# Merging the lookup and row-transpose PSUM banks into one ring of three, with a single fill numbering and one read counter

A Trainium2 kernel in raw Bass, reviewed for correctness before it was run.

## The reference

~~~python
import numpy as np
import jax
import jax.numpy as jnp
def _softmax(x, axis=-1):
    return jax.nn.softmax(x, axis=axis)
def _gelu(x):
    return jax.nn.gelu(x, approximate=True)
def _silu(x):
    return jax.nn.silu(x)
def _sigmoid(x):
    return jax.nn.sigmoid(x)
def _layernorm(x, axis=-1, eps=1e-05):
    m = jnp.mean(x, axis=axis, keepdims=True)
    v = jnp.var(x, axis=axis, keepdims=True)
    return (x - m) / jnp.sqrt(v + eps)
def _scatter_add(tgt, idx, src, axis=0):
    return tgt.at[idx].add(src)
def _segment_sum(src, seg, n):
    return jax.ops.segment_sum(src, seg, n)
kernel_name = 'mk_dlrm_tower_d1_rec_r8_5cd529'
def setup_inputs(seed: int=0):
    np.random.seed(seed)
    _w = jnp.asarray
    def _rec_inputs():
        import jax
        import jax.numpy as jnp
        _tk = jax.random.key(seed)
        ids = jnp.stack([jax.random.randint(jax.random.fold_in(_tk, 200 + f), (2048,), 0, v, jnp.int32) for f, v in enumerate([12500, 1250, 1250, 12500, 125000, 1250, 1250, 12500, 12500, 12500, 1000, 12500, 12500, 1000, 1250, 12500, 1250, 1000, 1250, 1000, 1250, 1000, 1250, 1000, 1000, 1250])], axis=1)
        tbl_0 = 0.05 * jax.random.normal(jax.random.fold_in(_tk, 500 + 0), (12500, 128), jnp.float32)
        tbl_1 = 0.05 * jax.random.normal(jax.random.fold_in(_tk, 500 + 1), (1250, 128), jnp.float32)
        tbl_2 = 0.05 * jax.random.normal(jax.random.fold_in(_tk, 500 + 2), (1250, 128), jnp.float32)
        tbl_3 = 0.05 * jax.random.normal(jax.random.fold_in(_tk, 500 + 3), (12500, 128), jnp.float32)
        tbl_4 = 0.05 * jax.random.normal(jax.random.fold_in(_tk, 500 + 4), (125000, 128), jnp.float32)
        tbl_5 = 0.05 * jax.random.normal(jax.random.fold_in(_tk, 500 + 5), (1250, 128), jnp.float32)
        tbl_6 = 0.05 * jax.random.normal(jax.random.fold_in(_tk, 500 + 6), (1250, 128), jnp.float32)
        tbl_7 = 0.05 * jax.random.normal(jax.random.fold_in(_tk, 500 + 7), (12500, 128), jnp.float32)
        tbl_8 = 0.05 * jax.random.normal(jax.random.fold_in(_tk, 500 + 8), (12500, 128), jnp.float32)
        tbl_9 = 0.05 * jax.random.normal(jax.random.fold_in(_tk, 500 + 9), (12500, 128), jnp.float32)
        tbl_10 = 0.05 * jax.random.normal(jax.random.fold_in(_tk, 500 + 10), (1000, 128), jnp.float32)
        tbl_11 = 0.05 * jax.random.normal(jax.random.fold_in(_tk, 500 + 11), (12500, 128), jnp.float32)
        tbl_12 = 0.05 * jax.random.normal(jax.random.fold_in(_tk, 500 + 12), (12500, 128), jnp.float32)
        tbl_13 = 0.05 * jax.random.normal(jax.random.fold_in(_tk, 500 + 13), (1000, 128), jnp.float32)
        tbl_14 = 0.05 * jax.random.normal(jax.random.fold_in(_tk, 500 + 14), (1250, 128), jnp.float32)
        tbl_15 = 0.05 * jax.random.normal(jax.random.fold_in(_tk, 500 + 15), (12500, 128), jnp.float32)
        tbl_16 = 0.05 * jax.random.normal(jax.random.fold_in(_tk, 500 + 16), (1250, 128), jnp.float32)
        tbl_17 = 0.05 * jax.random.normal(jax.random.fold_in(_tk, 500 + 17), (1000, 128), jnp.float32)
        tbl_18 = 0.05 * jax.random.normal(jax.random.fold_in(_tk, 500 + 18), (1250, 128), jnp.float32)
        tbl_19 = 0.05 * jax.random.normal(jax.random.fold_in(_tk, 500 + 19), (1000, 128), jnp.float32)
        tbl_20 = 0.05 * jax.random.normal(jax.random.fold_in(_tk, 500 + 20), (1250, 128), jnp.float32)
        tbl_21 = 0.05 * jax.random.normal(jax.random.fold_in(_tk, 500 + 21), (1000, 128), jnp.float32)
        tbl_22 = 0.05 * jax.random.normal(jax.random.fold_in(_tk, 500 + 22), (1250, 128), jnp.float32)
        tbl_23 = 0.05 * jax.random.normal(jax.random.fold_in(_tk, 500 + 23), (1000, 128), jnp.float32)
        tbl_24 = 0.05 * jax.random.normal(jax.random.fold_in(_tk, 500 + 24), (1000, 128), jnp.float32)
        tbl_25 = 0.05 * jax.random.normal(jax.random.fold_in(_tk, 500 + 25), (1250, 128), jnp.float32)
        _rk = jax.random.fold_in(_tk, 7)
        r_dense_features = -0.000520686 + 1.00062 * jax.random.normal(jax.random.fold_in(_rk, 101), (2048, 128), jnp.float32)
        W_top1 = 0.0405887 * jax.random.normal(jax.random.fold_in(_tk, 801), (607, 512), jnp.float32)
        W_top2 = 0.0441942 * jax.random.normal(jax.random.fold_in(_tk, 802), (512, 256), jnp.float32)
        W_top3 = 0.0625 * jax.random.normal(jax.random.fold_in(_tk, 803), (256, 1), jnp.float32)
        b_top1 = jnp.zeros((512,), jnp.float32)
        b_top2 = jnp.zeros((256,), jnp.float32)
        return (r_dense_features, ids, tbl_0, tbl_1, tbl_2, tbl_3, tbl_4, tbl_5, tbl_6, tbl_7, tbl_8, tbl_9, tbl_10, tbl_11, tbl_12, tbl_13, tbl_14, tbl_15, tbl_16, tbl_17, tbl_18, tbl_19, tbl_20, tbl_21, tbl_22, tbl_23, tbl_24, tbl_25, W_top1, b_top1, W_top2, b_top2, W_top3)
    r_dense_features, ids, tbl_0, tbl_1, tbl_2, tbl_3, tbl_4, tbl_5, tbl_6, tbl_7, tbl_8, tbl_9, tbl_10, tbl_11, tbl_12, tbl_13, tbl_14, tbl_15, tbl_16, tbl_17, tbl_18, tbl_19, tbl_20, tbl_21, tbl_22, tbl_23, tbl_24, tbl_25, W_top1, b_top1, W_top2, b_top2, W_top3 = _rec_inputs()
    def _L0_rec_setup():
        import jax, jax.numpy as jnp
        import numpy as np
        F = 26
        key = jax.random.key(seed)
        k1, k2 = jax.random.split(key)
        B, D = (2048, 128)
        dense_features = jax.random.normal(k1, (B, D), dtype=jnp.float32)
        sparse_features = jax.random.normal(k2, (B, F, D), dtype=jnp.float32)
        return {'dense_features': dense_features, 'sparse_features': sparse_features}
    _L0_rec_all = _L0_rec_setup()
    _L0_rec_in = {k: v for k, v in _L0_rec_all.items() if k in ()}
    del _L0_rec_all
    return {'r_dense_features': r_dense_features, 'ids': ids, 'tbl_0': tbl_0, 'tbl_1': tbl_1, 'tbl_2': tbl_2, 'tbl_3': tbl_3, 'tbl_4': tbl_4, 'tbl_5': tbl_5, 'tbl_6': tbl_6, 'tbl_7': tbl_7, 'tbl_8': tbl_8, 'tbl_9': tbl_9, 'tbl_10': tbl_10, 'tbl_11': tbl_11, 'tbl_12': tbl_12, 'tbl_13': tbl_13, 'tbl_14': tbl_14, 'tbl_15': tbl_15, 'tbl_16': tbl_16, 'tbl_17': tbl_17, 'tbl_18': tbl_18, 'tbl_19': tbl_19, 'tbl_20': tbl_20, 'tbl_21': tbl_21, 'tbl_22': tbl_22, 'tbl_23': tbl_23, 'tbl_24': tbl_24, 'tbl_25': tbl_25, 'W_top1': W_top1, 'b_top1': b_top1, 'W_top2': W_top2, 'b_top2': b_top2, 'W_top3': W_top3}
def reference(r_dense_features, ids, tbl_0, tbl_1, tbl_2, tbl_3, tbl_4, tbl_5, tbl_6, tbl_7, tbl_8, tbl_9, tbl_10, tbl_11, tbl_12, tbl_13, tbl_14, tbl_15, tbl_16, tbl_17, tbl_18, tbl_19, tbl_20, tbl_21, tbl_22, tbl_23, tbl_24, tbl_25, W_top1, b_top1, W_top2, b_top2, W_top3):
    import jax
    import jax.numpy as jnp
    def _L0_rec_ref(dense_features, sparse_features):
        import jax, jax.numpy as jnp
        import numpy as np
        F = 26
        B, D = dense_features.shape
        combined = jnp.concatenate((dense_features[:, None, :], sparse_features), axis=1)
        interactions = jnp.einsum('bfd,bgd->bfg', combined, combined)
        iu, ju = jnp.triu_indices(F + 1, k=1)
        interactions_flat = interactions[:, iu, ju]
        return jnp.concatenate((dense_features, interactions_flat), axis=1)
    e = jnp.stack([tbl_0[ids[:, 0]], tbl_1[ids[:, 1]], tbl_2[ids[:, 2]], tbl_3[ids[:, 3]], tbl_4[ids[:, 4]], tbl_5[ids[:, 5]], tbl_6[ids[:, 6]], tbl_7[ids[:, 7]], tbl_8[ids[:, 8]], tbl_9[ids[:, 9]], tbl_10[ids[:, 10]], tbl_11[ids[:, 11]], tbl_12[ids[:, 12]], tbl_13[ids[:, 13]], tbl_14[ids[:, 14]], tbl_15[ids[:, 15]], tbl_16[ids[:, 16]], tbl_17[ids[:, 17]], tbl_18[ids[:, 18]], tbl_19[ids[:, 19]], tbl_20[ids[:, 20]], tbl_21[ids[:, 21]], tbl_22[ids[:, 22]], tbl_23[ids[:, 23]], tbl_24[ids[:, 24]], tbl_25[ids[:, 25]]], axis=1)
    z = _L0_rec_ref(r_dense_features, e)
    z = z.reshape(z.shape[0], -1)
    h = jnp.concatenate([z, r_dense_features], axis=1)
    h = jnp.maximum(h @ W_top1 + b_top1, 0.0)
    h = jnp.maximum(h @ W_top2 + b_top2, 0.0)
    y = h @ W_top3
    return y
_drawn_inputs = setup_inputs
def setup_inputs(seed=0):
    import zlib
    import numpy as np
    out = dict(_drawn_inputs(seed))
    spreads = {'b_top1': (0.0, 0.1), 'b_top2': (0.0, 0.1)}
    factors = {}
    for name, (base, spread) in spreads.items():
        noise = np.random.default_rng([zlib.crc32(name.encode()), seed]).standard_normal(out[name].shape)
        drawn = base * np.exp(spread * noise) if base else spread * noise
        out[name] = jnp.asarray(drawn.astype(out[name].dtype))
    for name, factor in factors.items():
        out[name] = (out[name] * factor).astype(out[name].dtype)
    return out
~~~

## The kernel before

This version passed the check below.

~~~python
import numpy as np
import concourse.bass as bass
from concourse import mybir
from contextlib import ExitStack
F32 = mybir.dt.float32
F32R = mybir.dt.float32r
I32 = mybir.dt.int32
ALU = mybir.AluOpType
ACT = mybir.ActivationFunctionType
P = 128
D = 128
BATCH = 2048
TILES = BATCH // P
LAST = TILES - 1
JT = 2
BLOCKS = TILES // JT
BS = JT * P
N_TABLES = 26
SMALL = (10, 13, 17, 19, 21, 23, 24, 25)
SMALL_ROWS = (1000,) * 7 + (1250,)
LARGE = tuple(f for f in range(N_TABLES) if f not in SMALL)
CP = 125
CH = tuple(r // CP for r in SMALL_ROWS)
CH_AT = tuple(sum(CH[:k]) for k in range(len(CH)))
MAX_CH = max(CH)
NS, NG = len(SMALL), len(LARGE)
SLOTS = 1 + NS + NG
ORDER = (0,) + tuple(1 + f for f in SMALL) + tuple(1 + f for f in LARGE)
LOOKUPS = BLOCKS * NS
GS = 4
GROUPS = P // GS
BANK = 512
SEGS = 4
SEG_GROUPS = GROUPS // SEGS
BANK_GROUPS = 4
SEG_BANKS = SEG_GROUPS // BANK_GROUPS
W = P // GS
FT = P * W
OWN = (GS - 1) * W + SLOTS
FEAT_TILES = 4
TB = 4
CHUNK = tuple((g, min(TB, NG - g)) for g in range(0, NG, TB))
NC = len(CHUNK)
SLOTS_OF_ROWS = 6
TURNS_AT = ((0,), (1,), (2,), tuple(range(3, NC)))
PAIRS = SLOTS * (SLOTS - 1) // 2
DELTAS = PAIRS // SLOTS
XW = SLOTS + DELTAS
PC = 3
PR = PAIRS // PC
H1, H2 = 512, 256
N1, N2 = H1 // P, H2 // P
WHOLE_FIRST = (1, 3, 5, 7)
WANTED = 8
DENSE = 4
def lookup_at(t, s):
    u = SEGS * (t % 2) + s
    return (t // 2 + 1) * NS + u if u < NS and t // 2 + 1 < BLOCKS else None
def arrivals(q):
    return sum(16 * CHUNK[i % NC][1] for i in range(q % SLOTS_OF_ROWS, q + 1, SLOTS_OF_ROWS))
def tower_program(nc, gather_ids, small_ids, dense_cols, dense_rows, small_tables, large_tables,
                  w_pairs, w_dense, w_dense2, w2, w3, b1, b2, y):
    ctx = ExitStack()
    with ctx:
        def sb(name, shape, dt=F32):
            return ctx.enter_context(nc.sbuf_tensor(name, shape, dt))
        def sem(name):
            return ctx.enter_context(nc.semaphore(name))
        rows = sb("rows", [P, SLOTS_OF_ROWS, TB * D])
        feats = sb("feats", [P, FEAT_TILES * FT])
        onehot = [sb(f"onehot{i}", [CP, MAX_CH, BS], F32R) for i in range(2)]
        table_hi = sb("table_hi", [CP, sum(CH) * D], F32R)
        table_lo = sb("table_lo", [CP, sum(CH) * D], F32R)
        wanted = [sb(f"wanted{i}", [P, BS], I32) for i in range(WANTED)]
        row_no_i = sb("row_no_i", [CP, sum(sorted(set(CH)))], I32)
        row_no = sb("row_no", [CP, sum(sorted(set(CH)))])
        one = sb("one", [CP, 1])
        ids = sb("ids", [P, TILES, NG], I32)
        ident = sb("ident", [P, P])
        diag = [sb(f"diag{i}", [P, GROUPS * SLOTS]) for i in range(2)]
        table = sb("table", [P, W * XW])
        pairs = sb("pairs", [P, PAIRS])
        pairs_t = sb("pairs_t", [PR, PC * P])
        dense = [sb(f"dense{i}", [P, P]) for i in range(DENSE)]
        w1_sb = sb("w1_sb", [P, (PC + 1) * H1])
        w_add = sb("w_add", [P, H1])
        w2_sb = sb("w2_sb", [P, N1 * H2])
        w3_sb = sb("w3_sb", [P, N2])
        b1_sb = sb("b1_sb", [P, N1])
        b2_sb = sb("b2_sb", [P, N2])
        h1 = sb("h1", [P, N1 * P])
        h2 = sb("h2", [P, N2 * P])
        y_sb = sb("y_sb", [1, 2 * P])
        turn = [ctx.enter_context(nc.psum_tensor(f"turn{i}", [P, BANK], F32)) for i in range(2)]
        prod = [ctx.enter_context(nc.psum_tensor(f"prod{i}", [P, SEG_BANKS * BANK], F32)) for i in range(2)]
        look = ctx.enter_context(nc.psum_tensor("look", [P, BANK], F32))
        mlp = ctx.enter_context(nc.psum_tensor("mlp", [P, BANK], F32))
        ids_first_in = sem("ids_first_in")
        ids_rest_in = sem("ids_rest_in")
        gathered = [sem(f"gathered{i}") for i in range(SLOTS_OF_ROWS)]
        wanted_in = [sem(f"wanted_in{i}") for i in range(WANTED)]
        raw_in = [sem(f"raw_in{i}") for i in range(NS)]
        dense_in = [sem(f"dense_in{i}") for i in range(DENSE)]
        w_dense_in = sem("w_dense_in")
        w_in = sem("w_in")
        w1_ready = sem("w1_ready")
        ident_zero = sem("ident_zero")
        ident_ready = sem("ident_ready")
        row_no_made = sem("row_no_made")
        one_made = sem("one_made")
        diag_ready = sem("diag_ready")
        row_no_ready = sem("row_no_ready")
        pads_ready = sem("pads_ready")
        hi_ready = [sem(f"hi_ready{i}") for i in range(NS)]
        lo_ready = [sem(f"lo_ready{i}") for i in range(NS)]
        onehot_ready = sem("onehot_ready")
        look_full = sem("look_full")
        look_read = sem("look_read")
        turn_full = sem("turn_full")
        turn_read = sem("turn_read")
        dense_placed = sem("dense_placed")
        prod_full = sem("prod_full")
        prod_read = sem("prod_read")
        table_made = sem("table_made")
        table_wrapped = sem("table_wrapped")
        pairs_made = sem("pairs_made")
        pairs_turned = sem("pairs_turned")
        pairs_t_ready = sem("pairs_t_ready")
        l1_full = sem("l1_full")
        h1_ready = sem("h1_ready")
        l2_full = sem("l2_full")
        h2_ready = sem("h2_ready")
        l3_full = sem("l3_full")
        y_ready = sem("y_ready")
        y_stored = [sem(f"y_stored{i}") for i in range(2)]
        tail_l1_full = sem("tail_l1_full")
        tail_h1_ready = [sem(f"tail_h1_ready{i}") for i in range(2)]
        tail_l2_full = sem("tail_l2_full")
        tail_h2_ready = [sem(f"tail_h2_ready{i}") for i in range(2)]
        def slots_of(t):
            return feats[:, t % FEAT_TILES * FT:(t % FEAT_TILES + 1) * FT].rearrange("d (b w) -> d w b", w=W)
        def raw_table(k):
            if CH[k] == MAX_CH:
                return table[0:CP, 0:CH[k] * D]
            return feats[0:CP, 2 * FT + k * CH[k] * D:2 * FT + (k + 1) * CH[k] * D]
        def part_of(part, k):
            return part[:, CH_AT[k] * D:(CH_AT[k] + CH[k]) * D]
        def row_nos_at(h):
            return sum(x for x in set(CH) if x < h)
        def tail_bank(n):
            return prod[n // SEG_BANKS][:, (n % SEG_BANKS) * BANK:(n % SEG_BANKS) * BANK + P]
        def look_bank(v):
            return mlp if v < NS and v % 2 else look
        block = ctx.enter_context(nc.Block())
        @block.sync
        def _(sp):
            def load_wanted(v):
                if v >= WANTED:
                    sp.wait_ge(onehot_ready, v - WANTED + 1)
                sp.dma_start(wanted[v % WANTED][:, :],
                             small_ids[v // NS:v // NS + 1, v % NS, :].broadcast_to([P, BS]))\
                    .then_inc(wanted_in[v % WANTED], 16)
            def load_table(k):
                src = small_tables[k].rearrange("(p c) d -> p (c d)", c=CH[k])
                for a, b in ((0, 112), (112, CP)):
                    sp.dma_start(raw_table(k)[a:b, :], src[a:b, :]).then_inc(raw_in[k], 16)
            def load_dense(t):
                if t >= DENSE:
                    sp.wait_ge(l1_full, t - DENSE + 1)
                sp.dma_start(dense[t % DENSE][:, :], dense_rows[t]).then_inc(dense_in[t % DENSE], 16)
            def store_result(t):
                sp.wait_ge(y_ready, t + 1)
                sp.dma_start(y[t:t + 1, :], y_sb[:, (t % 2) * P:(t % 2 + 1) * P]).then_inc(y_stored[t % 2], 16)
            for k in range(NS):
                load_wanted(k)
                load_table(k)
                if k == 3:
                    load_dense(0)
            sp.dma_start(w1_sb[:, PC * H1:], w_dense).then_inc(w_dense_in, 16)
            sp.dma_start(w_add[:, :], w_dense2).then_inc(w_dense_in, 16)
            for v in range(NS, NS + WANTED - 1):
                load_wanted(v)
            load_dense(1)
            sp.dma_start(w1_sb[0:PR, 0:PC * H1].rearrange("p (c n) -> p c n", c=PC),
                         w_pairs.rearrange("c p n -> p c n")).then_inc(w_in, 16)
            sp.dma_start(w2_sb[:, :].rearrange("p (c n) -> p c n", c=N1),
                         w2.rearrange("(c p) n -> p c n", c=N1)).then_inc(w_in, 16)
            sp.dma_start(w3_sb[:, :], w3).then_inc(w_in, 16)
            sp.dma_start(b1_sb[:, :], b1).then_inc(w_in, 16)
            sp.dma_start(b2_sb[:, :], b2).then_inc(w_in, 16)
            for t in range(TILES):
                for s in range(SEGS):
                    v = lookup_at(t, s)
                    if v is not None and v + WANTED - 1 < LOOKUPS:
                        load_wanted(v + WANTED - 1)
                    if s == 1 and t + 2 < TILES:
                        load_dense(t + 2)
                    if s == 1 and t >= 2:
                        store_result(t - 2)
            store_result(TILES - 2)
            store_result(TILES - 1)
            for i in range(2):
                sp.wait_ge(y_stored[i], 16 * TILES // 2)
        @block.gpsimd
        def _(gp):
            for h in sorted(set(CH)):
                gp.iota(row_no_i[:, row_nos_at(h):row_nos_at(h) + h], pattern=[[1, h]], base=0, channel_multiplier=h)\
                    .then_inc(row_no_made, 1)
            gp.memset(ident[:, :], 0.0).then_inc(ident_zero, 1)
            gp.wait_ge(ident_zero, 1)
            gp.affine_select(out=ident[:, :], in_=ident[:, :], compare_op=ALU.not_equal, fill=1.0,
                             base=0, pattern=[[-1, P]], channel_multiplier=1).then_inc(ident_ready, 1)
            gp.wait_ge(ids_first_in, 16)
            for t in range(TILES):
                if t == 1:
                    gp.wait_ge(ids_rest_in, 16)
                for k, (g, m) in enumerate(CHUNK):
                    q = NC * t + k
                    if q >= SLOTS_OF_ROWS:
                        gp.wait_ge(turn_full, q - SLOTS_OF_ROWS + 1)
                    for f in range(m):
                        gp.indirect_dma_start(rows[:, q % SLOTS_OF_ROWS, f * D:(f + 1) * D], None, large_tables[g + f],
                                              bass.IndirectOffsetOnAxis(ap=ids[:, t, g + f:g + f + 1], axis=0))\
                            .then_inc(gathered[q % SLOTS_OF_ROWS], 16)
        @block.scalar
        def _(act):
            def round_table(k):
                act.wait_ge(raw_in[k], 32)
                nc.scalar.activation(part_of(table_hi, k), raw_table(k), ACT.Copy).then_inc(hi_ready[k], 1)
            def empty_lookup(v):
                act.wait_ge(look_full, v + 1)
                if v == NS:
                    act.wait_ge(pads_ready, FEAT_TILES)
                at = v // NS % 2 * JT * FT
                nc.scalar.activation(feats[:, at:at + JT * FT].rearrange("d (b w) -> d w b", w=W)[:, 1 + v % NS, :],
                                     look_bank(v)[:, 0:BS], ACT.Copy)\
                    .then_inc(look_read, 1)
            def empty_turn(t, k):
                q, (g, m) = NC * t + k, CHUNK[k]
                act.wait_ge(turn_full, q + 1)
                nc.scalar.activation(slots_of(t)[:, 1 + NS + g:1 + NS + g + m, :],
                                     turn[q % 2][:, 0:m * P].rearrange("d (f b) -> d f b", f=m), ACT.Copy)\
                    .then_inc(turn_read, 1)
            def place_dense(t):
                act.wait_ge(dense_in[t % DENSE], 16 * (t // DENSE + 1))
                nc.scalar.activation(slots_of(t)[:, 0, :].rearrange("d (n s) -> d n s", s=GS),
                                     dense[t % DENSE][:, :].rearrange("d (s n) -> d n s", s=GS), ACT.Copy)\
                    .then_inc(dense_placed, 1)
            def read_products(t, s):
                act.wait_ge(prod_full, SEGS * t + s + 1)
                if s == 0 and t >= 2:
                    act.wait_ge(table_made, t - 1)
                for i in range(GS):
                    last = nc.scalar.activation(
                        diag[t % 2][W * i:W * i + SLOTS, s * SEG_GROUPS * SLOTS:(s + 1) * SEG_GROUPS * SLOTS],
                        prod_part(prod[s % 2], i), ACT.Copy)
                last.then_inc(prod_read, 1)
            def copy_pairs(t, bank=mlp):
                act.wait_ge(pairs_turned, t + 1)
                nc.scalar.activation(pairs_t[:, :], bank[0:PR, 0:PC * P], ACT.Copy).then_inc(pairs_t_ready, 1)
            def copy_result(t):
                act.wait_ge(l3_full, t + 1)
                if t >= 2:
                    act.wait_ge(y_stored[t % 2], 16 * (t // 2))
                nc.scalar.activation(y_sb[:, (t % 2) * P:(t % 2 + 1) * P], mlp[0:1, 0:P], ACT.Copy).then_inc(y_ready, 1)
            act.dma_start(ids[:, 0, :], gather_ids[0]).then_inc(ids_first_in, 16)
            act.dma_start(ids[:, 1:, :], gather_ids[1:].rearrange("t p n -> p t n")).then_inc(ids_rest_in, 16)
            act.wait_ge(one_made, 1)
            nc.scalar.activation(y_sb[0:1, 0:1], one[0:1, :], ACT.Relu)
            round_table(0)
            round_table(2)
            empty_lookup(0)
            round_table(1)
            empty_lookup(1)
            round_table(4)
            empty_lookup(2)
            empty_turn(0, 0)
            round_table(3)
            empty_lookup(3)
            place_dense(0)
            round_table(6)
            empty_lookup(4)
            empty_turn(0, 1)
            round_table(5)
            empty_lookup(5)
            empty_turn(0, 2)
            empty_lookup(6)
            empty_turn(0, 3)
            round_table(7)
            empty_lookup(7)
            empty_turn(0, 4)
            act.wait_ge(diag_ready, 2)
            for t in range(LAST):
                for s in range(SEGS):
                    read_products(t, s)
                    if s == 0 and t >= 2:
                        copy_result(t - 2)
                    if t + 1 < TILES:
                        for k in TURNS_AT[s]:
                            empty_turn(t + 1, k)
                        if s == 1:
                            place_dense(t + 1)
                    if (v := lookup_at(t, s)) is not None:
                        empty_lookup(v)
                    if s == 1 and t >= 1:
                        copy_pairs(t - 1)
            read_products(LAST, 0)
            copy_result(LAST - 2)
            read_products(LAST, 1)
            copy_pairs(LAST - 1)
            read_products(LAST, 2)
            read_products(LAST, 3)
            act.wait_ge(l1_full, LAST)
            for n in range(N1):
                last = nc.scalar.activation(h1[:, n * P:(n + 1) * P], mlp[:, n * P:(n + 1) * P], ACT.Relu,
                                            bias=b1_sb[:, n:n + 1])
            last.then_inc(h1_ready, 1)
            copy_pairs(LAST, look)
            for n in range(0, N1, 2):
                act.wait_ge(tail_l1_full, n + 1)
                nc.scalar.activation(h1[:, n * P:(n + 1) * P], tail_bank(n), ACT.Relu, bias=b1_sb[:, n:n + 1])\
                    .then_inc(tail_h1_ready[0], 1)
            copy_result(LAST - 1)
            act.wait_ge(tail_l2_full, 1)
            nc.scalar.activation(h2[:, 0:P], turn[0][:, 0:P], ACT.Relu, bias=b2_sb[:, 0:1])\
                .then_inc(tail_h2_ready[0], 1)
            copy_result(LAST)
        @block.vector
        def _(dve):
            def one_hot(v):
                dve.wait_ge(wanted_in[v % WANTED], 16 * (v // WANTED + 1))
                if v >= 2:
                    dve.wait_ge(look_full, v - 1)
                h = CH[v % NS]
                for c in range(row_nos_at(h), row_nos_at(h) + h):
                    made = nc.vector.tensor_scalar(onehot[v % 2][:, c - row_nos_at(h), :], wanted[v % WANTED][0:CP, :],
                                                   row_no[:, c:c + 1], None, ALU.is_equal)
                made.then_inc(onehot_ready, 1)
            def second_part(k):
                dve.wait_ge(hi_ready[k], 1)
                nc.vector.tensor_tensor(part_of(table_lo, k), raw_table(k), part_of(table_hi, k).bitcast(F32),
                                        ALU.subtract).then_inc(lo_ready[k], 1)
            def make_table(t):
                dve.wait_ge(prod_read, SEGS * (t + 1))
                if t:
                    dve.wait_ge(pairs_made, t)
                by_row = table[:, :].rearrange("p (i x) -> p i x", x=XW)
                nc.vector.transpose(by_row[:, :, 0:SLOTS].rearrange("p i j -> p j i"),
                                    diag[t % 2][:, :].rearrange("p (n j) -> p j n", j=SLOTS)).then_inc(table_made, 1)
                dve.wait_ge(table_made, t + 1)
                wrapped = slice(SLOTS - DELTAS, SLOTS)
                nc.vector.tensor_copy(by_row[:, wrapped, SLOTS:XW], by_row[:, wrapped, 0:DELTAS])\
                    .then_inc(table_wrapped, 1)
                dve.wait_ge(table_wrapped, t + 1)
                if t:
                    dve.wait_ge(pairs_turned, t)
                after = bass.AP(tensor=table[:, :].tensor, offset=1, ap=[[W * XW, P], [XW + 1, SLOTS], [1, DELTAS]])
                nc.vector.tensor_copy(pairs[:, :].rearrange("p (i k) -> p i k", k=DELTAS), after)\
                    .then_inc(pairs_made, 1)
            def finish(out, bank, bias, n):
                return nc.vector.tensor_scalar(out[:, n * P:(n + 1) * P], bank, bias[:, n:n + 1], 0.0, ALU.add, ALU.max)
            def finish_first_layer(t):
                dve.wait_ge(l1_full, t + 1)
                for n in range(N1):
                    last = finish(h1, mlp[:, n * P:(n + 1) * P], b1_sb, n)
                last.then_inc(h1_ready, 1)
            def finish_second_layer(t):
                dve.wait_ge(l2_full, t + 1)
                for n in range(N2):
                    last = finish(h2, mlp[:, n * P:(n + 1) * P], b2_sb, n)
                last.then_inc(h2_ready, 1)
            for i in range(2):
                nc.vector.memset(slots_of(i)[:, SLOTS:W, :], 0.0).then_inc(pads_ready, 1)
            nc.vector.memset(one[:, :], 1.0).then_inc(one_made, 1)
            dve.wait_ge(row_no_made, len(set(CH)))
            nc.vector.tensor_copy(row_no[:, :], row_no_i[:, :]).then_inc(row_no_ready, 1)
            dve.wait_ge(row_no_ready, 1)
            for k in range(NS):
                one_hot(k)
                if k not in WHOLE_FIRST:
                    second_part(k)
            second_part(1)
            one_hot(NS)
            second_part(3)
            second_part(5)
            second_part(7)
            for k in range(NS):
                dve.wait_ge(lo_ready[k], 1)
            dve.wait_ge(look_full, NS)
            for i in range(2, FEAT_TILES):
                nc.vector.memset(slots_of(i)[:, SLOTS:W, :], 0.0).then_inc(pads_ready, 1)
            for i in range(2):
                nc.vector.memset(diag[i][:, :], 0.0).then_inc(diag_ready, 1)
            dve.wait_ge(w_dense_in, 32)
            nc.vector.tensor_tensor(w1_sb[:, PC * H1:], w1_sb[:, PC * H1:], w_add[:, :], ALU.add).then_inc(w1_ready, 1)
            for t in range(TILES):
                for s in range(SEGS):
                    v = lookup_at(t, s)
                    if v is not None and v + 1 < LOOKUPS:
                        one_hot(v + 1)
                    if s == 0 and t >= 1:
                        make_table(t - 1)
                        if t == 1:
                            dve.wait_ge(w_in, 5 * 16)
                    if s == 2 and 1 <= t < LAST:
                        finish_first_layer(t - 1)
                    if s == 3 and 1 <= t < LAST:
                        finish_second_layer(t - 1)
            make_table(LAST)
            finish_second_layer(LAST - 1)
            for n in range(1, N1, 2):
                dve.wait_ge(tail_l1_full, n + 1)
                finish(h1, tail_bank(n), b1_sb, n).then_inc(tail_h1_ready[1], 1)
            dve.wait_ge(tail_l2_full, 2)
            finish(h2, turn[1][:, 0:P], b2_sb, 1).then_inc(tail_h2_ready[1], 1)
        @block.tensor
        def _(pe):
            def look_up(v):
                k = v % NS
                if v == k and k in WHOLE_FIRST:
                    pe.wait_ge(raw_in[k], 32)
                elif v == k or v == NS + k and k in WHOLE_FIRST:
                    pe.wait_ge(hi_ready[k], 1)
                    pe.wait_ge(lo_ready[k], 1)
                pe.wait_ge(onehot_ready, v + 1)
                if v >= NS:
                    pe.wait_ge(look_read, v)
                elif v >= 2:
                    pe.wait_ge(look_read, v - 1)
                if v == k and k in WHOLE_FIRST:
                    for c in range(CH[k]):
                        last = nc.tensor.matmul(look_bank(v)[:, 0:BS], raw_table(k)[:, c * D:(c + 1) * D],
                                                onehot[v % 2][:, c, :].bitcast(F32), start=(c == 0), stop=(c == CH[k] - 1))
                else:
                    for c in range(CH[k]):
                        for part in (table_hi, table_lo):
                            last = nc.tensor.matmul(look_bank(v)[:, 0:BS], part_of(part, k)[:, c * D:(c + 1) * D],
                                                    onehot[v % 2][:, c, :], start=(c == 0 and part is table_hi),
                                                    stop=(c == CH[k] - 1 and part is table_lo))
                last.then_inc(look_full, 1)
            def turn_rows(t, k):
                q, (g, m) = NC * t + k, CHUNK[k]
                pe.wait_ge(gathered[q % SLOTS_OF_ROWS], arrivals(q))
                if q >= 2:
                    pe.wait_ge(turn_read, q - 1)
                for f in range(m):
                    last = nc.tensor.transpose(turn[q % 2][:, f * P:(f + 1) * P],
                                               rows[:, q % SLOTS_OF_ROWS, f * D:(f + 1) * D], ident[:, :])
                last.then_inc(turn_full, 1)
            def products(t, s):
                m = SEGS * t + s
                if m == 2 * SEGS:
                    pe.wait_ge(pads_ready, FEAT_TILES)
                if s == 0:
                    pe.wait_ge(turn_read, NC * (t + 1))
                    pe.wait_ge(look_read, NS * (t // 2 + 1))
                    pe.wait_ge(dense_placed, t + 1)
                if m >= 2:
                    pe.wait_ge(prod_read, m - 1)
                for g in range(SEG_GROUPS):
                    at = t % FEAT_TILES * FT + (s * SEG_GROUPS + g) * P
                    own = feats[:, at:at + OWN]
                    group = feats[:, at:at + P]
                    to = (g // BANK_GROUPS) * BANK + (g % BANK_GROUPS) * GS * SLOTS
                    last = nc.tensor.matmul(prod[s % 2][0:OWN, to:to + GS * SLOTS], own,
                                            group.rearrange("d (s w) -> d s w", w=W)[:, :, 0:SLOTS],
                                            start=True, stop=True)
                last.then_inc(prod_full, 1)
            def turn_pairs(t, bank=mlp):
                pe.wait_ge(pairs_made, t + 1)
                if t and bank is mlp:
                    pe.wait_ge(y_ready, t)
                for c in range(PC):
                    last = nc.tensor.transpose(bank[0:PR, c * P:(c + 1) * P], pairs[:, c * PR:(c + 1) * PR], ident[:, :])
                last.then_inc(pairs_turned, 1)
            def first_layer(t):
                pe.wait_ge(pairs_t_ready, t + 1)
                pe.wait_ge(dense_in[t % DENSE], 16 * (t // DENSE + 1))
                for n in range(N1):
                    for c in range(PC):
                        nc.tensor.matmul(mlp[:, n * P:(n + 1) * P], w1_sb[0:PR, c * H1 + n * P:c * H1 + (n + 1) * P],
                                         pairs_t[:, c * P:(c + 1) * P], start=(c == 0), stop=False)
                    last = nc.tensor.matmul(mlp[:, n * P:(n + 1) * P],
                                            w1_sb[:, PC * H1 + n * P:PC * H1 + (n + 1) * P],
                                            dense[t % DENSE][:, :], start=False, stop=True)
                last.then_inc(l1_full, 1)
            def second_layer(t):
                pe.wait_ge(h1_ready, t + 1)
                for n in range(N2):
                    for c in range(N1):
                        last = nc.tensor.matmul(mlp[:, n * P:(n + 1) * P],
                                                w2_sb[:, c * H2 + n * P:c * H2 + (n + 1) * P],
                                                h1[:, c * P:(c + 1) * P], start=(c == 0), stop=(c == N1 - 1))
                last.then_inc(l2_full, 1)
            def third_layer(t):
                pe.wait_ge(h2_ready, t + 1)
                for c in range(N2):
                    last = nc.tensor.matmul(mlp[0:1, 0:P], w3_sb[:, c:c + 1], h2[:, c * P:(c + 1) * P],
                                            start=(c == 0), stop=(c == N2 - 1))
                last.then_inc(l3_full, 1)
            pe.wait_ge(ident_ready, 1)
            pe.wait_ge(pads_ready, 2)
            for k in range(NS):
                look_up(k)
                if 1 <= k <= NC:
                    turn_rows(0, k - 1)
            for t in range(LAST):
                for s in range(SEGS):
                    products(t, s)
                    if s == 0 and t >= 2:
                        third_layer(t - 2)
                    if t + 1 < TILES:
                        for k in TURNS_AT[s]:
                            turn_rows(t + 1, k)
                    if (v := lookup_at(t, s)) is not None:
                        look_up(v)
                    if t == 1 and s == 1:
                        pe.wait_ge(w1_ready, 1)
                        pe.wait_ge(w_in, 5 * 16)
                    if s == 1 and t >= 1:
                        turn_pairs(t - 1)
                    if s == 2 and t >= 1:
                        first_layer(t - 1)
                    if s == 3 and t >= 1:
                        second_layer(t - 1)
            products(LAST, 0)
            third_layer(LAST - 2)
            products(LAST, 1)
            turn_pairs(LAST - 1)
            products(LAST, 2)
            products(LAST, 3)
            first_layer(LAST - 1)
            last_dense = dense[LAST % DENSE]
            pe.wait_ge(dense_in[LAST % DENSE], 16 * TILES // DENSE)
            pe.wait_ge(prod_read, SEGS * TILES)
            for n in range(N1):
                nc.tensor.matmul(tail_bank(n), w1_sb[:, PC * H1 + n * P:PC * H1 + (n + 1) * P], last_dense[:, :],
                                 start=True, stop=False)
            turn_pairs(LAST, look)
            second_layer(LAST - 1)
            pe.wait_ge(pairs_t_ready, TILES)
            for n in range(N1):
                for c in range(PC):
                    last = nc.tensor.matmul(tail_bank(n), w1_sb[0:PR, c * H1 + n * P:c * H1 + (n + 1) * P],
                                            pairs_t[:, c * P:(c + 1) * P], start=False, stop=(c == PC - 1))
                last.then_inc(tail_l1_full, 1)
            third_layer(LAST - 1)
            for n in range(N2):
                for c in range(N1):
                    pe.wait_ge(tail_h1_ready[c % 2], c // 2 + 1)
                    last = nc.tensor.matmul(turn[n][:, 0:P], w2_sb[:, c * H2 + n * P:c * H2 + (n + 1) * P],
                                            h1[:, c * P:(c + 1) * P], start=(c == 0), stop=(c == N1 - 1))
                last.then_inc(tail_l2_full, 1)
            pe.wait_ge(y_ready, LAST)
            for c in range(N2):
                pe.wait_ge(tail_h2_ready[c], 1)
                last = nc.tensor.matmul(mlp[0:1, 0:P], w3_sb[:, c:c + 1], h2[:, c * P:(c + 1) * P],
                                        start=(c == 0), stop=(c == N2 - 1))
            last.then_inc(l3_full, 1)
def prod_part(buf, i):
    return buf[W * i:W * i + SLOTS, :].rearrange("p (k r) -> p k r", k=SEG_BANKS)[:, :, 0:BANK_GROUPS * GS * SLOTS]\
        .rearrange("p k (g r) -> p k g r", g=BANK_GROUPS)[:, :, :, i * SLOTS:(i + 1) * SLOTS]
def kernel(**inputs):
    import concourse.bacc as bacc
    from concourse import mybir as _mybir
    from concourse.bass_utils import run_bass_kernel_spmd
    arr = {k: np.ascontiguousarray(v) for k, v in inputs.items()}
    ids, x, w1 = arr["ids"], arr["r_dense_features"], arr["W_top1"]
    by_column = ids.reshape(TILES, GS, GROUPS, N_TABLES).transpose(0, 2, 1, 3).reshape(TILES, P, N_TABLES)
    x_column = x.reshape(TILES, GS, GROUPS, D).transpose(0, 2, 1, 3).reshape(BLOCKS, BS, D)
    first = np.arange(SLOTS).repeat(DELTAS)
    second = (first + np.tile(np.arange(1, DELTAS + 1), SLOTS)) % SLOTS
    a, c = np.array(ORDER)[first], np.array(ORDER)[second]
    lo, hi = np.minimum(a, c), np.maximum(a, c)
    pair_row = D + lo * SLOTS - lo * (lo + 1) // 2 + hi - lo - 1
    feeds = {
        "gather_ids": by_column[:, :, list(LARGE)],
        "small_ids": by_column.reshape(BLOCKS, BS, N_TABLES)[:, :, list(SMALL)].transpose(0, 2, 1),
        "dense_cols": x_column.transpose(0, 2, 1),
        "dense_rows": x.reshape(TILES, P, D).transpose(0, 2, 1),
        **{f"tbl_{f}": arr[f"tbl_{f}"] for f in range(N_TABLES)},
        "w_pairs": w1[pair_row].reshape(PC, PR, H1),
        "w_dense": w1[:D],
        "w_dense2": w1[D + PAIRS:],
        "w2": arr["W_top2"],
        "w3": arr["W_top3"].reshape(N2, P).T,
        "b1": arr["b_top1"].reshape(N1, P).T,
        "b2": arr["b_top2"].reshape(N2, P).T,
    }
    feeds = {f"in_{k}": np.ascontiguousarray(v) for k, v in feeds.items()}
    nc = bacc.Bacc("TRN2", target_bir_lowering=False, num_devices=1)
    ap = {k: nc.dram_tensor(k, v.shape, _mybir.dt.from_np(v.dtype), kind="ExternalInput").ap()
          for k, v in feeds.items()}
    y = nc.dram_tensor("out_y", (TILES, P), F32, kind="ExternalOutput").ap()
    tower_program(nc, ap["in_gather_ids"], ap["in_small_ids"], ap["in_dense_cols"], ap["in_dense_rows"],
                  [ap[f"in_tbl_{f}"] for f in SMALL], [ap[f"in_tbl_{f}"] for f in LARGE],
                  ap["in_w_pairs"], ap["in_w_dense"], ap["in_w_dense2"], ap["in_w2"], ap["in_w3"],
                  ap["in_b1"], ap["in_b2"], y)
    r = run_bass_kernel_spmd(nc, [feeds], core_ids=[0])
    return r.results[0]["out_y"].reshape(BATCH, 1)
~~~

## The change

The change replaces two `turn` banks, one `look` bank and the borrowed `mlp` bank with a ring of three PSUM banks, `side`, shared by one-hot lookups and row transposes. `side_of_look` and `side_of_turn` give every fill a number. The bank is that number modulo 3, and one semaphore, `side_read`, replaces `look_read` and `turn_read`. This lets steady-state lookups run further ahead of the Scalar engine's evacuation and frees `mlp` from the prologue, while PSUM stays at eight banks.

~~~diff
--- before.py
+++ after.py
@@ -55,8 +55,23 @@
 DENSE = 4
 def lookup_at(t, s):
     u = SEGS * (t % 2) + s
     return (t // 2 + 1) * NS + u if u < NS and t // 2 + 1 < BLOCKS else None
+SIDES = 3
+AHEAD = 2
+FIRST_SIDES = NS + NC
+TILE_SIDES = NC + SEGS
+def side_of_look(v):
+    if v < NS:
+        return v if v < AHEAD else min(2 * v - AHEAD + 1, v + NC)
+    u = v - NS
+    return FIRST_SIDES + u // SEGS * TILE_SIDES + u % SEGS * 2 + (2 if u % SEGS == SEGS - 1 else 1)
+def side_of_turn(t, k):
+    if t == 0:
+        return AHEAD + 2 * k
+    if t == TILES - 1:
+        return FIRST_SIDES + (TILES - 2) * TILE_SIDES + k
+    return FIRST_SIDES + (t - 1) * TILE_SIDES + min(2 * k, NC + 2)
 def arrivals(q):
     return sum(16 * CHUNK[i % NC][1] for i in range(q % SLOTS_OF_ROWS, q + 1, SLOTS_OF_ROWS))
 def tower_program(nc, gather_ids, small_ids, dense_cols, dense_rows, small_tables, large_tables,
                   w_pairs, w_dense, w_dense2, w2, w3, b1, b2, y):
@@ -90,11 +105,10 @@
         b2_sb = sb("b2_sb", [P, N2])
         h1 = sb("h1", [P, N1 * P])
         h2 = sb("h2", [P, N2 * P])
         y_sb = sb("y_sb", [1, 2 * P])
-        turn = [ctx.enter_context(nc.psum_tensor(f"turn{i}", [P, BANK], F32)) for i in range(2)]
+        side = [ctx.enter_context(nc.psum_tensor(f"side{i}", [P, BANK], F32)) for i in range(SIDES)]
         prod = [ctx.enter_context(nc.psum_tensor(f"prod{i}", [P, SEG_BANKS * BANK], F32)) for i in range(2)]
-        look = ctx.enter_context(nc.psum_tensor("look", [P, BANK], F32))
         mlp = ctx.enter_context(nc.psum_tensor("mlp", [P, BANK], F32))
         ids_first_in = sem("ids_first_in")
         ids_rest_in = sem("ids_rest_in")
         gathered = [sem(f"gathered{i}") for i in range(SLOTS_OF_ROWS)]
@@ -114,11 +128,10 @@
         hi_ready = [sem(f"hi_ready{i}") for i in range(NS)]
         lo_ready = [sem(f"lo_ready{i}") for i in range(NS)]
         onehot_ready = sem("onehot_ready")
         look_full = sem("look_full")
-        look_read = sem("look_read")
         turn_full = sem("turn_full")
-        turn_read = sem("turn_read")
+        side_read = sem("side_read")
         dense_placed = sem("dense_placed")
         prod_full = sem("prod_full")
         prod_read = sem("prod_read")
         table_made = sem("table_made")
@@ -148,10 +161,8 @@
         def row_nos_at(h):
             return sum(x for x in set(CH) if x < h)
         def tail_bank(n):
             return prod[n // SEG_BANKS][:, (n % SEG_BANKS) * BANK:(n % SEG_BANKS) * BANK + P]
-        def look_bank(v):
-            return mlp if v < NS and v % 2 else look
         block = ctx.enter_context(nc.Block())
         @block.sync
         def _(sp):
             def load_wanted(v):
@@ -232,16 +243,17 @@
                 if v == NS:
                     act.wait_ge(pads_ready, FEAT_TILES)
                 at = v // NS % 2 * JT * FT
                 nc.scalar.activation(feats[:, at:at + JT * FT].rearrange("d (b w) -> d w b", w=W)[:, 1 + v % NS, :],
-                                     look_bank(v)[:, 0:BS], ACT.Copy)\
-                    .then_inc(look_read, 1)
+                                     side[side_of_look(v) % SIDES][:, 0:BS], ACT.Copy)\
+                    .then_inc(side_read, 1)
             def empty_turn(t, k):
                 q, (g, m) = NC * t + k, CHUNK[k]
+                bank = side[side_of_turn(t, k) % SIDES]
                 act.wait_ge(turn_full, q + 1)
                 nc.scalar.activation(slots_of(t)[:, 1 + NS + g:1 + NS + g + m, :],
-                                     turn[q % 2][:, 0:m * P].rearrange("d (f b) -> d f b", f=m), ACT.Copy)\
-                    .then_inc(turn_read, 1)
+                                     bank[:, 0:m * P].rearrange("d (f b) -> d f b", f=m), ACT.Copy)\
+                    .then_inc(side_read, 1)
             def place_dense(t):
                 act.wait_ge(dense_in[t % DENSE], 16 * (t // DENSE + 1))
                 nc.scalar.activation(slots_of(t)[:, 0, :].rearrange("d (n s) -> d n s", s=GS),
                                      dense[t % DENSE][:, :].rearrange("d (s n) -> d n s", s=GS), ACT.Copy)\
@@ -314,16 +326,16 @@
             for n in range(N1):
                 last = nc.scalar.activation(h1[:, n * P:(n + 1) * P], mlp[:, n * P:(n + 1) * P], ACT.Relu,
                                             bias=b1_sb[:, n:n + 1])
             last.then_inc(h1_ready, 1)
-            copy_pairs(LAST, look)
+            copy_pairs(LAST, side[2])
             for n in range(0, N1, 2):
                 act.wait_ge(tail_l1_full, n + 1)
                 nc.scalar.activation(h1[:, n * P:(n + 1) * P], tail_bank(n), ACT.Relu, bias=b1_sb[:, n:n + 1])\
                     .then_inc(tail_h1_ready[0], 1)
             copy_result(LAST - 1)
             act.wait_ge(tail_l2_full, 1)
-            nc.scalar.activation(h2[:, 0:P], turn[0][:, 0:P], ACT.Relu, bias=b2_sb[:, 0:1])\
+            nc.scalar.activation(h2[:, 0:P], side[0][:, 0:P], ACT.Relu, bias=b2_sb[:, 0:1])\
                 .then_inc(tail_h2_ready[0], 1)
             copy_result(LAST)
         @block.vector
         def _(dve):
@@ -411,9 +423,9 @@
             for n in range(1, N1, 2):
                 dve.wait_ge(tail_l1_full, n + 1)
                 finish(h1, tail_bank(n), b1_sb, n).then_inc(tail_h1_ready[1], 1)
             dve.wait_ge(tail_l2_full, 2)
-            finish(h2, turn[1][:, 0:P], b2_sb, 1).then_inc(tail_h2_ready[1], 1)
+            finish(h2, side[1][:, 0:P], b2_sb, 1).then_inc(tail_h2_ready[1], 1)
         @block.tensor
         def _(pe):
             def look_up(v):
                 k = v % NS
@@ -422,39 +434,37 @@
                 elif v == k or v == NS + k and k in WHOLE_FIRST:
                     pe.wait_ge(hi_ready[k], 1)
                     pe.wait_ge(lo_ready[k], 1)
                 pe.wait_ge(onehot_ready, v + 1)
-                if v >= NS:
-                    pe.wait_ge(look_read, v)
-                elif v >= 2:
-                    pe.wait_ge(look_read, v - 1)
+                if side_of_look(v) >= SIDES:
+                    pe.wait_ge(side_read, side_of_look(v) - SIDES + 1)
                 if v == k and k in WHOLE_FIRST:
                     for c in range(CH[k]):
-                        last = nc.tensor.matmul(look_bank(v)[:, 0:BS], raw_table(k)[:, c * D:(c + 1) * D],
+                        last = nc.tensor.matmul(side[side_of_look(v) % SIDES][:, 0:BS], raw_table(k)[:, c * D:(c + 1) * D],
                                                 onehot[v % 2][:, c, :].bitcast(F32), start=(c == 0), stop=(c == CH[k] - 1))
                 else:
                     for c in range(CH[k]):
                         for part in (table_hi, table_lo):
-                            last = nc.tensor.matmul(look_bank(v)[:, 0:BS], part_of(part, k)[:, c * D:(c + 1) * D],
+                            last = nc.tensor.matmul(side[side_of_look(v) % SIDES][:, 0:BS], part_of(part, k)[:, c * D:(c + 1) * D],
                                                     onehot[v % 2][:, c, :], start=(c == 0 and part is table_hi),
                                                     stop=(c == CH[k] - 1 and part is table_lo))
                 last.then_inc(look_full, 1)
             def turn_rows(t, k):
                 q, (g, m) = NC * t + k, CHUNK[k]
                 pe.wait_ge(gathered[q % SLOTS_OF_ROWS], arrivals(q))
-                if q >= 2:
-                    pe.wait_ge(turn_read, q - 1)
+                n = side_of_turn(t, k)
+                if n >= SIDES:
+                    pe.wait_ge(side_read, n - SIDES + 1)
                 for f in range(m):
-                    last = nc.tensor.transpose(turn[q % 2][:, f * P:(f + 1) * P],
+                    last = nc.tensor.transpose(side[n % SIDES][:, f * P:(f + 1) * P],
                                                rows[:, q % SLOTS_OF_ROWS, f * D:(f + 1) * D], ident[:, :])
                 last.then_inc(turn_full, 1)
             def products(t, s):
                 m = SEGS * t + s
                 if m == 2 * SEGS:
                     pe.wait_ge(pads_ready, FEAT_TILES)
                 if s == 0:
-                    pe.wait_ge(turn_read, NC * (t + 1))
-                    pe.wait_ge(look_read, NS * (t // 2 + 1))
+                    pe.wait_ge(side_read, max(side_of_turn(t, NC - 1), side_of_look(NS * (t // 2 + 1) - 1)) + 1)
                     pe.wait_ge(dense_placed, t + 1)
                 if m >= 2:
                     pe.wait_ge(prod_read, m - 1)
                 for g in range(SEG_GROUPS):
@@ -535,9 +545,9 @@
             pe.wait_ge(prod_read, SEGS * TILES)
             for n in range(N1):
                 nc.tensor.matmul(tail_bank(n), w1_sb[:, PC * H1 + n * P:PC * H1 + (n + 1) * P], last_dense[:, :],
                                  start=True, stop=False)
-            turn_pairs(LAST, look)
+            turn_pairs(LAST, side[2])
             second_layer(LAST - 1)
             pe.wait_ge(pairs_t_ready, TILES)
             for n in range(N1):
                 for c in range(PC):
@@ -547,9 +557,9 @@
             third_layer(LAST - 1)
             for n in range(N2):
                 for c in range(N1):
                     pe.wait_ge(tail_h1_ready[c % 2], c // 2 + 1)
-                    last = nc.tensor.matmul(turn[n][:, 0:P], w2_sb[:, c * H2 + n * P:c * H2 + (n + 1) * P],
+                    last = nc.tensor.matmul(side[n][:, 0:P], w2_sb[:, c * H2 + n * P:c * H2 + (n + 1) * P],
                                             h1[:, c * P:(c + 1) * P], start=(c == 0), stop=(c == N1 - 1))
                 last.then_inc(tail_l2_full, 1)
             pe.wait_ge(y_ready, LAST)
             for c in range(N2):
~~~

## The check

The check is the build for the chip, then a run in the instruction-level simulator with its race detector on. The run must end, and the outputs must be finite and agree with the reference within bounds. The ways it can end:

A. it passes
B. a data race: two accesses to the same memory (SBUF, PSUM or DRAM) that nothing orders, a PSUM bank conflict among them
C. a semaphore race: a wait that different increments can meet, or an increment or clear that is not ordered with a wait and can change what the wait sees
D. deadlock or hang: instructions wait on each other for ever, whether the build finds the cycle, the simulator stops, or the run times out
E. NaN or inf turns up in an output or on the way
F. wrong values: finite, but they differ from the reference by more than the check allows
G. a read of memory that was never written or still holds another tile's data, or an access out of bounds
H. the build refuses the kernel: no space, an operand or instruction that the hardware rules do not allow, or a check of the builder such as low-precision accumulation
I. the chip stops the program with an error

## The review, before the run

**PSUM space.** Three `side` banks, two `prod` tensors of two banks each and one `mlp` bank make eight. This fits.

**The ring's contract.** Fill n uses `side[n % SIDES]` and waits `side_read >= n - SIDES + 1`, that is n-2 reads. By itself, that protects fill n-3 for every n only if the Scalar engine empties fills in exactly their numbered order. For the gates alone to suffice, both engines therefore need the same sequence.

**Numbering against the Tensor engine, prologue.** The loop `look_up(k)` then `turn_rows(0, k - 1)` issues L0 L1 T0 L2 T1 L3 T2 L4 T3 L5 T4 L6 L7. The formulas give looks 0,1,3,5,7,9,11,12 and turns 2,4,6,8,10. Numbers 0..12 match the fill order.

**Numbering against the Scalar engine, prologue.** The list of `empty_lookup` / `empty_turn` calls is unchanged by the diff. It runs L0 L1 L2 T0 L3 L4 T1 L5 T2 L6 T3 L7 T4, which is numbers 0,1,3,2,5,7,4,9,6,11,8,12,10. The two orders differ from the third read on. The old code tolerated this because lookups and turns had separate banks and counters.

- L3 is fill 5 in bank 2 and waits `side_read >= 3`. The third increment comes from reading L2, not T0. T0 (fill 2) also sits in bank 2 and is the fourth read. T0 spans all 512 columns and L3 writes columns 0..255, so the bytes overlap.
- Other waits before L3 do not help. As a `WHOLE_FIRST` lookup it waits `raw_in[3]`, which is a DMA, and `onehot_ready >= 4`. The Vector engine reaches that after `hi_ready[0]`, `hi_ready[2]` and `look_full >= 2`, all independent of `empty_turn(0, 0)`. T1's `gathered` wait has no link to the Scalar engine's read of T0. The Scalar engine waits on `look_full >= 4` only after it has read T0. So the Tensor engine's write and the Scalar engine's read are unordered in one bank, the collision case of the Trainium skill's PSUM page.
- L4 (fill 7, bank 1) is gated by five reads, the fifth being L3. T1 in that bank is read seventh, after `empty_lookup(4)` has waited for L4. T1 is therefore always overwritten before it is read. L5 over T2 (bank 0) and L6 over T3 (bank 2) repeat this. These accesses are ordered but give wrong embeddings for tile 0.

**Deadlock.** For every prologue gate, the last required read is of a fill already issued: L2's gate needs L0, T2's needs T0, T3's needs L4, L7's needs L6. Nothing blocks, and `products(0, 0)` waits for 13 reads, the full total.

**Steady state.** Per tile both engines use T0 L T1 L T2 L T3 T4 L, and the formulas give 0..8, matching `TILE_SIDES = 9`. Tile 14 has only turns, numbered +k. The total is 13 + 14·9 + 5 = 144 reads. `products(t, 0)` waits on the larger of the last turn and the needed look, which is correct from 13 onward because the reads are then in order.

**Tail.** `side[2]` for `turn_pairs(LAST, ...)` and `side[0]`/`side[1]` for layer two come after the tile 15 products waited for all 144 reads. Safe.

**Semaphore races.** All `side_read` increments come from one engine in program order, so each wait is met by one fixed increment. It is just the wrong one in the prologue.

**Other buffers.** `rows` reuse through `turn_full`, one-hot reuse through `look_full`, and the `diag`, `pairs` and `dense` paths are unchanged. `mlp` loses its prologue use, which removes hazards. Dtypes and matmul operands are unchanged, and each fill still starts its own group.

**Least trusted place.** The unchanged Scalar prologue order against the shared `side_read` count, first at L3 over T0. The race detector should see that before the output comparison sees the overwritten turns.

Chances: A 2%, B 86%, C 1%, D 2%, E 1%, F 7%, G 1%, H 0%, I 0%.

Forecast: B

## The result

The version failed with a data race.

~~~text
PsumBankConflict: PSUM bank conflict (core 0): PE WRITE(side2) and the earlier Activation READ(side2) both use PSUM bank 2, partitions 0-31, and nothing orders them: the earlier instruction is Activation instruction #11 and engine PE is only synchronized with Activation instructions through #10. Two engines may not access one 2048-byte PSUM bank within the same 32-partition quadrant at the same time, reads included and whether or not their bytes overlap (here partitions 0-127 on Activation and 0-127 on PE): the bank is one single-ported RAM per partition and the hardware does not arbitrate. On trn2 the NEFF runs to completion and NRT reports TRAINIUM_NC_ERROR_TYPE_PSUM_COLLISION (NRT_EXEC_COMPLETED_WITH_ERR, code 1004), a colliding read can return corrupted data and a colliding Activation or DVE write is mostly dropped; measured for every pairing of a PE write, an Activation read or write and a DVE read or write in one block, clean across quadrants and across banks. Order the two with a semaphore wait, or put them on different banks. (neuron-cc's scheduler fences such pairs, in a pass concourse does not run; Tile serializes the accesses to each PSUM bank.)
Prior Instruction I-1227 : ACT Activation wait:S[turn_full]>=1 out=[dt.float32@feats_set+9:[[16384, 128], [1, 4], [32, 128]]] in=[dt.float32@side2_set:[[512, 128], [1, 512]], 0, 1, 0] func=ActivationFunctionType.Copy  update:S[side_read]++1
Current Instruction I-2981 :  PE Matmult wait:S[side_read]>=3 out=[dt.float32@side2_set:[[512, 128], [1, 256]]] in=[dt.float32@onehot1_set:[[2560, 125], [1, 256]], dt.float32@feats_set+11264:[[16384, 125], [1, 128]]] start_tensor_calc=True stop_tensor_calc=False tile_size=(128, 128) tile_position=(0, 0) 
~~~

## The repair

A later version passed the same check. Against the failing version:

~~~diff
--- before.py
+++ after.py
@@ -285,22 +285,22 @@
             round_table(1)
             empty_lookup(1)
             round_table(4)
+            empty_turn(0, 0)
             empty_lookup(2)
-            empty_turn(0, 0)
             round_table(3)
+            empty_turn(0, 1)
             empty_lookup(3)
             place_dense(0)
             round_table(6)
+            empty_turn(0, 2)
             empty_lookup(4)
-            empty_turn(0, 1)
             round_table(5)
+            empty_turn(0, 3)
             empty_lookup(5)
-            empty_turn(0, 2)
+            empty_turn(0, 4)
             empty_lookup(6)
-            empty_turn(0, 3)
             round_table(7)
             empty_lookup(7)
-            empty_turn(0, 4)
             act.wait_ge(diag_ready, 2)
             for t in range(LAST):
                 for s in range(SEGS):
~~~

## Which parts matter

Each of these was run through the same check:

- only the part of the repair at lines 288 to 291 (from `empty_lookup(2)`) of the failing version: failed with a data race ("RaceCondition: Single-core race (core 0) / READ(feats) without proper synchronization with prior op WRITE(feats) which is Activation instruction #26, but this READ is only synchronized with Activation instructions through #25. / Prior Instruction I-1257 : ACT Activation wait:S[turn_full]>=5 out=[dt.float32@feats_set+25:[[16384, 128], [1, 2], [32, 128]]] in=[dt.float32@side1_set:[[512, 128], [1, 256]], 0, 1, 0] func=ActivationFunctionType.Copy  update:S[side_read]++1")
- only the part of the repair at lines 294 to 303 (from `empty_lookup(4)`) of the failing version: failed with a data race, as before

## Why

**The rule that breaks.** Fill n of the ring goes to `side[n % SIDES]`. It is gated by `pe.wait_ge(side_read, side_of_look(v) - SIDES + 1)` or its twin in `turn_rows`, that is, by n-2 reads. The old contents of the bank are fill n-3. By itself the gate protects them only if the read of fill n-3 is among the first n-2 reads, as it is when read number j is always the read of fill j.

**The Tensor engine's order.** The prologue issues L0 L1 T0 L2 T1 L3 T2 L4 T3 L5 T4 L6 L7 (L a lookup, T a turn of tile 0). `side_of_look` and `side_of_turn` number these 0 to 12 in that order.

**The Scalar engine's order.** The change left the prologue calls as they were: L0 L1 L2 T0 L3 L4 T1 L5 T2 L6 T3 L7 T4. As fill numbers this is 0 1 3 2 5 7 4 9 6 11 8 12 10. With separate counters and banks for lookups and turns, that order had been harmless.

**How the message arises.** L3 is fill 5, in bank 2, and waits `side_read >= 3`. The third increment is the read of L2, because `empty_lookup(2)` stands before `empty_turn(0, 0)`. Fill 2, T0, is also in bank 2 and is read fourth.

The message agrees. The prior read has `turn_full>=1` and output `feats_set+9`, slot 1 + NS, so it is T0. The current matmul reads `feats_set+11264`, which is 2·4096 + 3·1024, the raw table of k = 3. Counting two DMAs, the early Relu, four table roundings and the reads of L0, L1 and L2, L2 is Activation instruction #10 and T0 is #11. That is the pair the tool names.

**Further damage.** L4 overwrites T1 in bank 1, L5 overwrites T2 in bank 0, and L6 overwrites T3 in bank 2, each before the turn is read. Each of those reads comes after the Scalar engine has waited for the overwriting lookup, so these pairs are ordered and are not races. They would be wrong values in tile 0. This is arithmetic, not run.

**The repair.** Moving the `empty_turn` calls gives reads in the order 0 to 12. The gate of n-2 reads then covers fill n-3 every time. This cures the fault, since the waits now mean what they were written to mean. No wait, bank or formula changes.

**The parts.**
- The part at lines 294 to 303 alone leaves `empty_lookup(2)` before `empty_turn(0, 0)`, so the same race returns. It also removes the only read of T1.
- The part at lines 288 to 291 alone puts T0 and T1 in place and removes the reported conflict. It leaves the old `empty_turn(0, 1)` after `empty_lookup(4)`, so T1 is read twice. The sequence then has 14 increments. `products(0, 0)` waits for 13, and the 13th is L7, Activation #25. T4, #26, writes `feats` and is not ordered before the products' read. This is the message printed, and it comes from the duplicated call.

Both parts are therefore needed together. By the arithmetic the moves of T0 to T3 are needed. The move of T4 is not shown to be: the next fill of its bank, fill 13, is issued after `products(0, 0)`, which waits for all 13 reads. The unmoved `round_table` and `place_dense` lines have no part in the cure.

**Not settled.** The swap of T0 and L2 alone was not run. By the arithmetic it would clear the reported conflict and leave T1, T2 and T3 overwritten. Renumbering and reissuing the fills on the Tensor engine in the Scalar engine's order was not run either.

## On a chip

Yes. The Trainium skill's PSUM page says the hardware does not arbitrate two engines in one bank and quadrant; it raises a collision error and colliding reads mostly return wrong data, though whether L3 and the T0 read meet in time on a given run is not shown. By the code's order, T1, T2 and T3 are partly overwritten before they are read whatever the timing, so tile 0 would be wrong even without a collision.

## The review in hindsight

The review was right in letter, place and mechanism. The step that decided it was to write the Scalar engine's prologue calls as fill numbers, "0,1,3,2,5,7,4,9,6,11,8,12,10", and set them beside the Tensor engine's 0 to 12. It then asked which read gives the third increment: "The third increment comes from reading L2, not T0."

It also closed the other ways L3 could have been ordered behind T0: the raw table DMA, `onehot_ready` and the Vector engine's waits. That made the pair a real race and not just a suspicious count. The tool names the same two instructions.

Its account of T1, T2 and T3 being overwritten in an ordered way is sound arithmetic, but the run stopped before it could be tested. No flaw in the review is shown by the runs.

## What to carry to other kernels

When separate buffers with separate counters are merged into one ring with one counter, a wait for a number of reads does not by itself show that the bank's old contents were read; check that the read of that fill is among the reads counted, which a consumer that empties out of the producer's fill order can break. Write both engines' sequences out as fill numbers, prologue included, and compare them entry by entry. An order that was harmless with two counters can become a race with one. Check the total as well: one duplicated read here let a later wait pass one instruction early.
